# A change to a kernel

A Trainium2 kernel in raw Bass. Each change is traced through the code before it is run; then its result is given, and at the end why.

## The inputs

From the reference program:

~~~python
kernel_name = 'mk_metaformer_d4_conv_nhwc256_r4_f9f41d'
~~~

The reference program's inputs, by name, type and shape:

~~~text
x: float32 [2, 16, 16, 64]
L0_conv_in_proj_w: float32 [64, 256]
L0_conv_conv_w: float32 [128, 128, 3, 3]
L0_conv_conv_b: float32 [128]
L0_conv_xproj_w: float32 [192, 128]
L0_conv_dt_w: float32 [4, 128, 16]
L0_conv_dt_b: float32 [4, 128]
L0_conv_A_logs: float32 [4, 128, 16]
L0_conv_Ds: float32 [4, 128]
L0_conv_out_proj_w: float32 [128, 64]
L0_ffn_Wr: float32 [64, 8]
L0_ffn_br: float32 [8]
L0_ffn_ln_g: float32 [8, 64]
L0_ffn_ln_b: float32 [8, 64]
L0_ffn_W1: float32 [8, 64, 256]
L0_ffn_b1: float32 [8, 256]
L0_ffn_W2: float32 [8, 256, 64]
L0_ffn_b2: float32 [8, 64]
L1_conv_qkv_w: float32 [192, 64]
L1_conv_qkv_b: float32 [192]
L1_conv_proj_w: float32 [64, 64]
L1_conv_proj_b: float32 [64]
L1_conv_rpb: float32 [8, 13, 13]
L1_ffn_Wg: float32 [64, 8]
L1_ffn_bg: float32 [8]
L1_ffn_W1: float32 [8, 64, 256]
L1_ffn_b1: float32 [8, 256]
L1_ffn_W2: float32 [8, 256, 64]
L1_ffn_b2: float32 [8, 64]
L2_conv_W1: float32 [64, 16]
L2_conv_b1: float32 [16]
L2_conv_W2: float32 [16, 36]
L2_conv_b2: float32 [36]
L2_ffn_gate_w: float32 [64, 8]
L2_ffn_gate_b: float32 [8]
L2_ffn_w1: float32 [8, 64, 256]
L2_ffn_b1: float32 [8, 256]
L2_ffn_w2: float32 [8, 256, 64]
L2_ffn_b2: float32 [8, 64]
L3_conv_W: float32 [64, 64]
L3_ffn_gate_w: float32 [64, 16]
L3_ffn_gate_b: float32 [16]
L3_ffn_w1: float32 [16, 64, 128]
L3_ffn_w2: float32 [16, 64, 128]
L3_ffn_w3: float32 [16, 128, 64]
~~~

## The kernel

This version passes the check below. Parts that the changes do not touch are left out, as marked.

~~~python
from contextlib import ExitStack
import concourse.bass as bass
from concourse import mybir
import numpy as np
ALU = mybir.AluOpType
ACT = mybir.ActivationFunctionType
F32 = mybir.dt.float32
BF16 = mybir.dt.bfloat16
X_AXIS = mybir.AxisListType.X
P = 128
BATCH, SIDE, CH = 2, 16, 64
TOKENS = BATCH * SIDE * SIDE
TB = TOKENS // P
HALVES = P // CH
BANK = 512
BIG = 1.0e30
FLT_MAX = 3.4028234663852886e38
INNER, STATE, RANK, DIRS = 128, 16, 16, 4
TILE_CH = P // STATE
GROUPS = 4
PER_GROUP = 32 // TILE_CH
SEQ = SIDE * SIDE
PARTS = 3
PAIRS_PER_DIR = GROUPS * PER_GROUP // 2
PAIRS = DIRS * PAIRS_PER_DIR
HC_SLOTS = 4
PAD = SIDE + 2
HEADS, HEAD_CH, WIN = 8, 8, 7
KEY_ROWS = 11
KEYS = KEY_ROWS * SIDE
KEY_HALF = KEYS // 2
KEY_ROW0 = [0, 5]
UNITS = TB * HEADS
TAPS, INV_GROUPS, INV_HID = 9, 4, 16
TAP_BLOCKS = [(0, 1), (4, 5), (6, 7), (3, 2), (8,)]
CAPACITY = 80
E_OF = [8, 8, 8, 16]
HID_BLOCKS = [16, 16, 16, 16]
LN_OF_FFN = [1, 3, 5, 7]
EPS = [1e-6, 1e-5, 1e-6, 1e-5, 1e-6, 1e-5, 1e-6, 1e-5]
RING = 8
W1_CHUNKS = [(1, 0), (2, 0), (3, 0), (3, 2048)]
HC_ON_DVE = 2
WARM_NORM = [0, 23, 17, 8, 17, 17, 23, 17]
LOG_FROM = 2.0 ** -6
LOG_C2, LOG_C1, LOG_C0 = 0.32755528, -1.5263569653, 3.0529197377
def build(nc, d, out):
    ctx = ExitStack()
    with ctx:
        def sb(name, shape, dt=F32):
            return ctx.enter_context(nc.sbuf_tensor(name, shape, dt))
        def sem(name):
            return ctx.enter_context(nc.semaphore(name))
        ps = ctx.enter_context(nc.psum_tensor("ps", [P, 8, BANK], F32))
        def bank(i):
            return ps[:, i, :]
        def turn_bank(n, image):
            return bank((0, 5 if n % 2 else 1)[image])
        c32 = sb("c32", [P, C32_COLS])
        c16 = sb("c16", [P, C16_COLS], BF16)
        def k32(name):
            o, n = C32_AT[name]
            return c32[:, o:o + n]
        def k16(name):
            o, n = C16_AT[name]
            return c16[:, o:o + n]
        ident, anti, stack_i = k32("ident"), k32("anti"), k32("stack_i")
        to_scan, anti_to_scan = k32("to_scan"), k32("anti_to_scan")
        state_sum = k32("state_sum").rearrange("p (m c) -> p m c", c=32)
        tap_sum = k32("tap_sum").rearrange("p (r c) -> p r c", c=CH)
        window = k32("window").rearrange("p (q k) -> p q k", k=KEYS)
        ident16, tri16, ones16 = k16("ident"), k16("tri"), k16("ones")
        spread = k16("spread").rearrange("p (m c) -> p m c", c=P)
        spread_w = {8: k16("spread_w8").rearrange("p (m c) -> p m c", c=P),
                    16: k16("spread_w16").rearrange("p (m c) -> p m c", c=P)}
        head_mask = k32("head_mask")
        rank_of = {8: k32("rank8"), 16: k32("rank16")}
        cols = sb("cols", [P, COLS_N])
        rows = sb("rows", [P, ROWS_N])
        def col(name, i=0):
            o = COLS_AT[name][0] + i
            return cols[:, o:o + 1]
        def colv(name):
            o, n = COLS_AT[name]
            return cols[:, o:o + n]
        def row(name):
            o, n = ROWS_AT[name]
            return rows[:, o:o + n]
        x = sb("x", [P, 9, TB, CH])
        xn = sb("xn", [P, TB, HALVES * CH])
        xt = sb("xt", [P, TOKENS])
        stats = sb("stats", [P, TB, 6])
        mv = sb("mv", [P, TB, 2])
# ... lines 94 to 114 left out
        def view(at, n):
            return arena[:, at:at + n]
        u = view(0, 2048).rearrange("p (k l) -> p k l", k=DIRS)
        zs = view(2048, 512)
# ... lines 119 to 137 left out
        gated = view(2560, 512)
        hid = view(0, RING * 512).rearrange("p (r l) -> p r l", r=RING)
        wb = view(4096, 4096).rearrange("p (q l) -> p q l", q=8)
        acc = view(8192, 512)
        tmp = view(8704, 1024).rearrange("p (r l) -> p r l", r=2)
        gate = view(9728, 1024).rearrange("p (r l) -> p r l", r=2)
        w1 = sb("w1_0", [P, 16 * P])[:]
        w1_parts = {1: [view(o, 1024).bitcast(BF16) for o in (11264, 12288)],
# ... lines 146 to 166 left out
        oh16 = sb("oh16", [P, 32], BF16)
        wp = sb("wp", [P, TB, 48], BF16)
        wt = view(10752, 256).bitcast(BF16)[0:48]
        nan_a = view(11008, 256)
# ... lines 171 to 196 left out
        gated_ready, proj_ps = sem("gated_ready"), sem("proj_ps")
        logits, gap, gap_act, w_ready, wt_ps, wt_sb = (sem(n) for n in ("logits", "gap", "gap_act", "w_ready", "wt_ps", "wt_sb"))
        hid_ps, hid_ready, y_ready, wb_ps, wb_sb, comb = (sem(n) for n in ("hid_ps", "hid_ready", "y_ready", "wb_ps", "wb_sb", "comb"))
        acc_ready, out_ps, gate_ready = sem("acc_ready"), sem("out_ps"), sem("gate_ready")
        oh_ready, count_ps = sem("oh_ready"), sem("count_ps")
        bias_ready = sem("bias_ready")
# ... lines 203 to 208 left out
        def high(v2d):
            return v2d.bitcast(BF16).rearrange("p (l two) -> p l two", two=2)[:, :, 1]
        def tiles(v, n=TB):
            return v.rearrange("p (t e) -> p t e", t=n)
        def spread_last(v, n):
            return v.unsqueeze(2).to_broadcast([v.shape[0], v.shape[1], n])
        def probs_copy(eng, h, g):
            eng.wait_ge(pt_ps, 2 * h + g + 1)
            if h >= 2:
                eng.wait_ge(pv, h - 1)
            src, dst = bank(5 + g)[0:KEY_HALF], pt[:, 2 * (h % 2) + g]
            if g == 0:
                eng.activation(dst, src, ACT.Copy).then_inc(pt_sb[0], 1)
            else:
                eng.tensor_copy(dst, src).then_inc(pt_sb[1], 1)
        pt_sb = [sem("pt_sb_act"), sem("pt_sb_dve")]
        qz_ready = [sem("qz_ready_dve"), sem("qz_ready_act")]
        def columns_first(v):
            return v.rearrange("p (b h w) -> p b w h", b=2, h=SIDE)
        def grid(v):
            return v.rearrange("p (b h w) -> p b h w", b=2, h=SIDE)
        def delta_u(eng, k):
            if k:
                eng.wait_ge(u_ready, 1)
                eng.wait_ge(u_back_ready, 2)
            eng.wait_ge(delta_ready, k + 1)
            eng.tensor_tensor(dd[:, k, 1], dd[:, k, 0], u[:, k], ALU.mult).then_inc(u_made(k)[0], 1)
        def u_made(k):
            return delta_u_ready[k // 2], k % 2 + 1
        def lost(eng, k):
            eng.wait_ge(z1_ready, k + 1)
            eng.tensor_tensor(z1[k], zmax[:, k], z1[k], ALU.subtract).then_inc(lost_ready, 1)
        def log1p(eng, k):
            on = int(k > 0)
            eng.wait_ge(lost_ready, k + 1)
            eng.wait_ge(log_ready, k + 1)
            eng.tensor_tensor(z1[k], z1[k], dd[:, k, 1], ALU.add).then_inc(log1p_ready[on], 1)
        pair_tiles = [[(2 * (i % 2) + s, (i % PAIRS_PER_DIR) // 2) for s in range(2)] for i in range(PAIRS)]
        @block.sync
        def _(sp):
            def get(name, dst, src):
                sp.dma_start(dst, src).then_inc(load[name], 16)
            get("x", x[:, 0], d["x"].rearrange("(t p) c -> p t c", p=P))
            get("c32", c32[:], d["c32"])
            get("cols", cols[:], d["cols"])
            get("w_in", w_in, d["w_in"])
            get("alog", alog, d["alog"])
            get("w_xdt", w_xdt, d["w_xdt"])
            get("w_dt", w_dt, d["w_dt"])
            get("w_conv", w_conv, d["w_conv"])
            get("w_bc", w_bc[:], d["w_bc"])
            get("c16", c16[:], d["c16"])
            get("rows", rows[:], d["rows"].partition_broadcast(P))
            get("w1_0", w1[CH:P, :], d["w1_0"])
            def stack(k):
                if k == 1:
                    sp.wait_ge(lost_ready, DIRS)
                    sp.wait_ge(log_ready, DIRS)
                if k >= 2:
                    sp.wait_ge(dspread, 2 * PAIRS_PER_DIR * (k - 1))
                    sp.wait_ge(uspread, PAIRS_PER_DIR * (k - 1))
                for part in range(PARTS):
                    if part == 0:
                        sp.wait_ge(*u_made(k))
                    else:
                        sp.wait_ge(rest_ready, 2 * k + part)
                    src = dd[:, k] if part == 0 else res[:, k % 2, part - 1]
                    sp.dma_start(stk[32 * part:32 * part + 32, k % 2], src).then_inc(stacked[k % 2], 16)
            get("w_out", w_out[:], d["w_out"])
            for f in range(4):
                get(f"wr_{f}", wr[f][:], d[f"wr_{f}"])
            stack(0)
            get("w2_0", w2[0], d["w2_0"])
            get("rpb", bias[:], d["rpb"])
            stack(1)
            get("w_qk", w_qk[:], d["w_qk"])
            get("w_v", w_v[:], d["w_v"])
            get("w_pr", w_pr[:], d["w_pr"])
            stack(2)
            get("w_i1", w_i1[:], d["w_i1"])
            sp.wait_ge(w_i2_padded, 1)
            get("w_i2", w_i2[0:INV_HID + 1], d["w_i2"])
            get("w_pt", w_pt[:], d["w_pt"])
            stack(3)
            sp.wait_ge(sum_done, PAIRS // 2)
            for c, (f, first) in enumerate(W1_CHUNKS):
                if c:
                    sp.wait_ge(w_split, 2 * c)
                for half in range(2):
                    sp.dma_start(stage[CH * half:CH * half + CH], d[f"w1_{f}"][:, first:first + 2048]).then_inc(w_staged, 16)
                if f > c:
                    get(f"w2_{f}", w2[f], d[f"w2_{f}"])
            sp.wait_ge(resid, 8)
            sp.dma_start(out.rearrange("(t p) c -> p t c", p=P), x[:, 8]).then_inc(stored, 16)
            sp.wait_ge(stored, 16)
        @block.gpsimd
        def _(pool):
            def rsqrt(n):
                w = 2 if n == 1 else 1
                pool.wait_ge(var_ready, n + 1)
                pool.tensor_tensor(rstd[:, 0:w], ve[:, 0:w], mhalf[:, 0:w], ALU.pow).then_inc(rstd_ready, 1)
# ... lines 310 to 325 left out
            for i in range(PAIRS - HC_ON_DVE):
                k = i // PAIRS_PER_DIR
                if i == 0:
                    pool.wait_ge(bc_sb, 2)
                elif i % PAIRS_PER_DIR == 0:
                    pool.wait_ge(bc_sb, 2 * k + 2)
                if i >= HC_SLOTS:
# ... lines 333 to 338 left out
            def weight_rest(c, step):
                if step == 0:
                    pool.wait_ge(w_staged, 32 * (c + 1))
                else:
                    pool.wait_ge(w_split, 2 * c + 1)
                w = stage[CH:P]
                pool.tensor_tensor(w, w, high(w), ALU.subtract).then_inc(w_rest, 1)
                pool.wait_ge(w_rest, 2 * c + step + 1)
# ... lines 347 to 374 left out
        def _(act):
            act.wait_ge(xt_padded, 1)
            def turned(n):
                m = P if n % 2 else CH
                act.wait_ge(xt_ps, 2 * n + 1)
                act.activation(xt[0:m, 0:SEQ], turn_bank(n, 0)[0:m, 0:SEQ], ACT.Copy).then_inc(xt_sb[0], 1)
                if n in (3, 5, 7):
                    act.activation(x_last[CH:P, 0:SEQ], turn_bank(n, 0)[CH:P, 0:SEQ], ACT.Copy).then_inc(x_twice, 1)
                    act.wait_ge(xt_sb[1], n + 1)
                    act.activation(x_last[CH:P, SEQ:], turn_bank(n, 1)[CH:P, 0:SEQ], ACT.Copy).then_inc(x_twice, 1)
            act.preload_act_table(ACT.Silu)
            turned(0)
            act.wait_ge(z_ps, 1)
            act.activation(zs, bank(2), ACT.Silu).then_inc(zs_ready, 1)
            act.wait_ge(load["cols"], 16)
            act.wait_ge(conv_ps, 1)
            act.activation(u[:, 0], bank(3), ACT.Silu, bias=col("conv_b")).then_inc(u0_ready, 1)
            act.preload_act_table_set("natural_log_exp_and_others")
            act.wait_ge(zeroed, 3)
            act.activation(log_at[:], log_from[:], ACT.Ln, bias=1.0).then_inc(log_at_ready, 1)
            def bc_copy(q):
                act.wait_ge(bc_ps, q + 1)
                if q == 4:
                    act.wait_ge(conv_ps, 1)
                act.activation(bc[:, q // 2, q % 2], bank(7), ACT.Copy).then_inc(bc_sb, 1)
            def log_of(k):
                act.wait_ge(zmax_ready, k + 1)
                act.activation(dd[:, k, 1], zmax[:, k], ACT.Ln, bias=1.0).then_inc(log_ready, 1)
            def square(k):
                act.wait_ge(zmin_ready, k + 1)
                act.activation(z_[k], zmin[k], ACT.Square, bias=half_c1[:]).then_inc(square_ready, 1)
# ... lines 406 to 426 left out
            for i in range(PAIRS):
# ... lines 428 to 433 left out
                for s, (g, m) in enumerate(pair_tiles[i]):
                    act.wait_ge(dspread, 2 * i + s + 1)
                    q = 16 * k + PER_GROUP * g + m
                    act.activation(da[:, i % 2, s].rearrange("p (b l) -> p b l", b=2)[:, :, 1:SEQ],
                                   bank(s).rearrange("p (b l) -> p b l", b=2)[:, :, 1:SEQ],
                                   ACT.Exp, scale=aneg[:, q:q + 1]).then_inc(exp_done, 1)
                if k == 0 and ii in (0, 2, 4):
                    square(1 + ii // 2)
                if k < DIRS - 1 and ii in (3, 5):
                    bc_copy(2 * (k + 1) + (ii == 5))
            def weight_split(c, step):
                f, first = W1_CHUNKS[c]
                act.wait_ge(w_rest, 2 * c + step + 1)
                act.activation(w1_parts[f][step][:, first:first + 2048], high(stage), ACT.Copy).then_inc(w_split, 1)
            def experts(f, func):
                base, base_w = 16 * f, 4 * f
                for j in range(16):
                    act.wait_ge(hid_ps, base + j + 1)
                    if j >= RING:
                        act.wait_ge(y_ready, base_w + (j - RING) // 4 + 1)
                    p, q = divmod(j, 4)
                    blk = 4 * p + 2 * (q % 2) + q // 2
                    b1 = b1f[:, blk:blk + 1] if f == 0 else col(f"b1_{f}", blk)
                    act.activation(hid[:, j % RING], bank(1 + j % 4), func, bias=b1).then_inc(hid_ready, 1)
                    if f < 2 and j in (4, 12):
                        weight_split(f, j // 12)
                    if f == 2 and j in (1, 11):
                        weight_split(2 + j // 11, 1 - j // 11)
                    if f == 2 and j == 1:
                        act.wait_ge(gap, f + 1)
                        act.activation(ex[:, 0:32], dl[:, 0:32], ACT.Exp).then_inc(gap_act, 1)
                    if j == 2 and f < 2:
                        act.wait_ge(gap, f + 1)
                        act.activation(th[:], m2[:], ACT.Tanh, scale=-0.5).then_inc(gap_act, 1)
                    if j % 4 == 3 and j > 3:
                        weight_copy(base_w, p - 1)
                weight_copy(base_w, 3)
            def weight_copy(base_w, p):
                act.wait_ge(wb_ps, base_w + p + 1)
                act.activation(wb[:, p], bank(7), ACT.Copy).then_inc(wb_sb, 1)
# ... lines 474 to 490 left out
                act.wait_ge(negmax, h + 1)
                if h >= 4:
                    act.wait_ge(pt_ps, 2 * (h - 4) + 2)
                for unit in range(TB * h, TB * h + TB):
                    act.activation(pr[:, unit % 16], sm[:, unit % 16], ACT.Exp, bias=nmx[:, unit:unit + 1],
                                   accum_out=rsum[:, unit:unit + 1]).then_inc(prob, 1)
                if h >= 2:
                    probs_copy(act, h - 2, 0)
            probs_copy(act, HEADS - 2, 0)
            probs_copy(act, HEADS - 1, 0)
            act.wait_ge(pv, 8)
            act.activation(at[:, 1], bank(7), ACT.Copy).then_inc(at_sb, 1)
            act.preload_act_table(ACT.Gelu)
            turned(3)
            experts(1, ACT.Gelu)
            act.preload_act_table(ACT.Exp)
            turned(4)
            act.wait_ge(zeroed, 6)
            act.wait_ge(xt_sb[0], 5)
            act.wait_ge(xt_sb[1], 5)
            act.activation(xpp[0:CH, :, 1:SIDE + 1, 1:SIDE + 1],
                           xt[0:CH].rearrange("p (b h w) -> p b h w", b=2, h=SIDE), ACT.Copy).then_inc(pad_ready, 1)
            act.wait_ge(ih_ps, 1)
            act.activation(ih[0:INV_HID], bank(1)[0:INV_HID], ACT.Identity,
                           bias=col("b_i1")[0:INV_HID]).then_inc(ih_sb, 1)
            weight_split(2, 0)
            turned(5)
            experts(2, ACT.Relu)
            weight_split(3, 1)
            act.preload_act_table(ACT.Silu)
            turned(6)
            turned(7)
            for j in range(16):
                act.wait_ge(hid_ps, 48 + j + 1)
                if j >= 2:
                    act.wait_ge(hid_ready, 48 + j - 1)
                act.activation(gate[:, j % 2], bank(1 + 2 * (j % 2)), ACT.Silu).then_inc(gate_ready, 1)
                if j == 2:
                    act.wait_ge(gap, 4)
                    act.activation(th[:], m2[:], ACT.Tanh, scale=-0.5).then_inc(gap_act, 1)
                if j % 2 == 1 and j >= 5:
                    weight_copy(12, (j - 5) // 2)
            weight_copy(12, 6)
            weight_copy(12, 7)
        @block.tensor
        def _(pe):
            def keep_warm(n, b=5):
                for _ in range(n):
                    pe.matmul(bank(b), idle[:, 0:P], idle[:], start=True, stop=True)
            def turn(n):
                if n:
                    keep_warm(WARM_NORM[n])
                    turned(n - 1)
                m = P if n % 2 else CH
                for t in range(TB):
                    pe.wait_ge(ln_ready, TB * n + t + 1)
                    last = pe.transpose(turn_bank(n, t // 2)[0:m, (t % 2) * P:(t % 2 + 1) * P], xn[:, t, 0:m], ident)
                    if t % 2:
                        last.then_inc(xt_ps, 1)
            def turned(n):
                for side in range(2):
                    pe.wait_ge(xt_sb[side], n + 1)
            def got(*names):
                for n in names:
                    pe.wait_ge(load[n], 16)
            pe.wait_ge(pool_step, 2)
            keep_warm(12)
            got("c32", "alog", "w_xdt", "w_dt")
            pe.transpose(bank(4)[:, 0:64], alog, ident[0:64, 0:64]).then_inc(prep_ps, 1)
            for k in range(DIRS):
                last = pe.matmul(bank(5)[:, k * P:(k + 1) * P], w_xdt[:, k], w_dt[:, k], start=True, stop=True)
            last.then_inc(fdt_ps, 1)
            turn(0)
            got("w_in")
            turned(0)
            pe.wait_ge(xt_padded, 1)
            pe.matmul(bank(1), w_in[:, 0:INNER], xt[:], start=True, stop=True).then_inc(xi_ps, 1)
            pe.matmul(bank(2), w_in[:, INNER:], xt[:], start=True, stop=True).then_inc(z_ps, 1)
            got("w_conv")
            pe.wait_ge(xp_ready, 1)
# ... lines 571 to 577 left out
            def dts(k):
                pe.matmul(bank(k), w_fdt[:, k], u[:, 0 if k < 2 else 2], start=True, stop=True).then_inc(dts_ps, 1)
            def bc_mm(q):
                if q:
                    pe.wait_ge(bc_sb, q)
                pe.matmul(bank(7), w_bc[:, q // 2, q % 2], u[:, 0 if q < 4 else 2], start=True, stop=True).then_inc(bc_ps, 1)
            dts(0)
            dts(1)
            pe.matmul(bank(5), anti, u[:, 0], start=True, stop=True).then_inc(rev_ps, 1)
            got("w_bc")
            bc_mm(0)
# ... lines 589 to 593 left out
            for a in range(2):
                pe.matmul(bank(6), d_mix[:, a], u[:, 2 * a], start=(a == 0), stop=False, skip_group_check=True)
            bc_mm(1)
            got("w1_0", "cols")
            pe.wait_ge(zeroed, 4)
            pe.wait_ge(aexp_ready, 1)
            for blk in range(16):
                last = pe.matmul(bank(4)[:, blk:blk + 1], w1[:, blk * P:(blk + 1) * P], col("ln_b", blk // 2),
                                 start=True, stop=True)
            last.then_inc(bias_seen, 1)
            def spread_pair(i):
                k = i // PAIRS_PER_DIR
                if i % PAIRS_PER_DIR == 0:
                    pe.wait_ge(stacked[k % 2], 16 * PARTS * (k // 2 + 1))
                if i >= 2:
                    pe.wait_ge(mul_done, i - 1)
                for s, (g, m) in enumerate(pair_tiles[i]):
                    last = pe.matmul(bank(2 + 2 * (i % 2) + s), spread[0:96, m], high(stk[0:96, k % 2, g, 1]),
                                     start=True, stop=True)
                last.then_inc(uspread, 1)
                for s, (g, m) in enumerate(pair_tiles[i]):
                    if i:
                        pe.wait_ge(exp_done, 2 * (i - 1) + s + 1)
                    pe.matmul(bank(s), spread[0:96, m], high(stk[0:96, k % 2, g, 0]),
                              start=True, stop=True).then_inc(dspread, 1)
            def sum_states(q):
                for i in (2 * q, 2 * q + 1):
                    if i < PAIRS - HC_ON_DVE:
                        pe.wait_ge(hc_done, i + 1)
                    else:
                        pe.wait_ge(hc_last, i + 1 - (PAIRS - HC_ON_DVE))
                    for s, (g, m) in enumerate(pair_tiles[i]):
                        last = pe.matmul(ps[32 * g:32 * g + 32, 6, :], state_sum[:, m], hc[:, i % HC_SLOTS, s],
                                         start=False, stop=(q == PAIRS // 2 - 1), skip_group_check=True)
                last.then_inc(sum_done, 1)
            got("c16")
# ... lines 630 to 635 left out
            for i in range(PAIRS):
                k, ii = divmod(i, PAIRS_PER_DIR)
                if i + 2 < PAIRS:
                    spread_pair(i + 2)
                if i >= 3 and i % 2:
                    sum_states((i - 3) // 2)
                if k < DIRS - 1 and ii in (2, 4):
                    bc_mm(2 * (k + 1) + (ii == 4))
            pe.wait_ge(bc_sb, 2 * DIRS)
            keep_warm(6, 7)
            sum_states(PAIRS // 2 - 1)
            pe.wait_ge(gated_ready, 1)
            got("w_out")
            for t in range(TB):
                last = pe.matmul(bank(1)[:, t * CH:(t + 1) * CH], gated[:, t * P:(t + 1) * P], w_out[:], start=True, stop=True)
            last.then_inc(proj_ps, 1)
            def experts(f):
                n, e_n = LN_OF_FFN[f], E_OF[f]
                pairs = e_n // 2
                base, base_w = 16 * f, 4 * f
                got(f"wr_{f}", f"w2_{f}")
                if f == 0:
                    got("w1_0")
                else:
                    pe.wait_ge(w_split, (0, 2, 4, 8)[f])
                turn(n)
                turned(n)
                for t in range(TB):
                    last = pe.matmul(bank(7)[:, t * e_n:(t + 1) * e_n], xt[:, t * P:(t + 1) * P], wr[f][:], start=True, stop=True)
                last.then_inc(logits, 1)
                if f == 0:
                    pe.wait_ge(w1_scaled, 1)
                per = 16 // pairs
                def products(wanted):
                    for part in range(PARTS):
                        if part == 1:
                            pe.wait_ge(x_rest_ready, f)
                        if part == 2:
                            pe.wait_ge(x_last_ready, f)
                            pe.wait_ge(x_twice, 2 * f)
                        for b, blk in wanted:
                            last = pe.matmul(bank(b), w1_parts[f][part // 2][:, blk * P:(blk + 1) * P],
                                             high((xt[:], x_rest, x_last)[part]), start=(part == 0), stop=(part == PARTS - 1),
                                             skip_group_check=True)
                            if part == PARTS - 1 and (f < 3 or b % 2 == 0):
                                last.then_inc(hid_ps, 1)
                def hidden(p):
                    if f and p == 0:
                        if f < 3:
                            products([(1 + q, 2 * (q % 2) + q // 2) for q in range(4)])
                        else:
                            products([(1 + 2 * j + h, 16 * h + j) for j in range(2) for h in range(2)])
                        return
                    for q in range(per):
                        j = per * p + q
                        if f < 3:
                            if j >= 4:
                                pe.wait_ge(hid_ready, base + j - 3)
                            blk = 4 * p + 2 * (q % 2) + q // 2
                            if f:
                                products([(1 + j % 4, blk)])
                            else:
                                pe.matmul(bank(1 + j % 4), w1[:, blk * P:(blk + 1) * P], xt[:], start=True, stop=True)\
                                  .then_inc(hid_ps, 1)
                        else:
                            if j >= 2:
                                pe.wait_ge(hid_ready, base + j - 1)
                            products([(1 + 2 * (j % 2), j), (2 + 2 * (j % 2), 16 + j)])
                def down(p, between=False):
                    if p >= 2:
                        pe.wait_ge(comb, base_w + p - 1)
                    for q in range(per):
                        if between and q == per // 2:
                            weights(p)
                        j = per * p + q
                        blk = 4 * p + 2 * (q % 2) + q // 2 if f < 3 else j
                        pe.wait_ge(hid_ready, base + j + 1)
                        o = CH * (q % 2)
                        last = pe.matmul(ps[o:o + CH, 5 + p % 2, :], w2[f][:, blk], hid[:, j % RING],
                                         start=(q < 2), stop=(q >= per - 2), skip_group_check=True)
                    last.then_inc(y_ready, 1)
                def weights(p):
                    if p == 0:
                        pe.wait_ge(w_ready, f + 1)
                        for t in range(TB):
                            last = pe.transpose(bank(7).bitcast(BF16)[0:PARTS * e_n, t * P:(t + 1) * P],
                                                wp[:, t, 0:PARTS * e_n], ident16)
                        last.then_inc(wt_ps, 1)
                        pe.wait_ge(wt_sb, f + 1)
                    elif p:
                        pe.wait_ge(wb_sb, base_w + p)
                    pe.matmul(bank(7), spread_w[e_n][0:PARTS * e_n, p], wt[0:PARTS * e_n, :], start=True, stop=True).then_inc(wb_ps, 1)
                hidden(0)
                if f == 2:
                    pe.wait_ge(oh_ready, 1)
                    for t in range(TB):
                        for t2 in range(t + 1):
                            last = pe.matmul(bank(0)[:, t * 8:t * 8 + 8], tri16 if t2 == t else ones16,
                                             oh16[:, t2 * 8:t2 * 8 + 8], start=(t2 == 0), stop=(t2 == t))
                    last.then_inc(count_ps, 1)
                lag = 0 if f < 3 else 1
                for p in range(1, pairs):
                    hidden(p)
                    if p - 1 - lag >= 0:
                        down(p - 1 - lag)
                        weights(p - 1 - lag)
                for p in range(pairs - 1 - lag, pairs):
                    down(p, between=(p == pairs - 1))
                    if p < pairs - 1:
                        weights(p)
                pe.wait_ge(acc_ready, f + 1)
                for t in range(TB):
                    pe.matmul(bank(0)[:, t * CH:(t + 1) * CH], acc[:, t * P:(t + 1) * P], stack_i,
                              start=(t == 0), stop=False, skip_group_check=True)
                pe.wait_ge(comb, base_w + pairs)
                for t in range(TB):
                    last = pe.matmul(bank(0)[:, t * CH:(t + 1) * CH], tmp[:, (pairs - 1) % 2, t * P:(t + 1) * P], stack_i,
                                     start=False, stop=(t == TB - 1), skip_group_check=True)
                last.then_inc(out_ps, 1)
            experts(0)
            got("w_qk", "w_v", "w_pr")
            turn(2)
            turned(2)
            for a in range(2):
                pe.matmul(bank(1 + a), w_qk[:, a], xt[:], start=True, stop=True).then_inc(qk_ps, 1)
            for t in range(TB):
                for kb in range(2):
                    k0 = (t // 2) * SEQ + KEY_ROW0[t % 2] * SIDE + kb * KEY_HALF
                    last = pe.matmul(bank(5)[0:KEY_HALF, (2 * t + kb) * CH:(2 * t + kb + 1) * CH],
                                     xt[:, k0:k0 + KEY_HALF], w_v[:], start=True, stop=True)
            last.then_inc(v_ps, 1)
            def scores(h):
                pe.wait_ge(qz_ready[h % 2], h // 2 + 1)
                if h >= 2:
                    pe.wait_ge(masked, TB * (h - 2) + TB)
                for t in range(TB):
                    unit = TB * h + t
                    k0 = (t // 2) * SEQ + KEY_ROW0[t % 2] * SIDE
                    o = 256 * (unit % 2)
                    last = pe.matmul(bank(1 + (unit // 2) % 4)[:, o:o + KEYS], qz[:, h, t * P:(t + 1) * P],
                                     kf[:, k0:k0 + KEYS], start=True, stop=True)
                    if t % 2:
                        last.then_inc(score, 1)
            def probs_turn(h):
                pe.wait_ge(normed, h + 1)
                for g in range(2):
                    if h:
                        pe.wait_ge(pt_sb[g], h)
                    for w in range(2):
                        for kb in range(2):
                            o = (2 * w + kb) * P
                            last = pe.transpose(bank(5 + g)[0:KEY_HALF, o:o + P],
                                                pr[:, (TB * h + 2 * g + w) % 16, kb * KEY_HALF:(kb + 1) * KEY_HALF], ident)
                    last.then_inc(pt_ps, 1)
            def values(h):
                o = 32 * (h % 4)
                for g in range(2):
                    pe.wait_ge(pt_sb[g], h + 1)
                    for w in range(2):
                        t = 2 * g + w
                        for kb in range(2):
                            last = pe.matmul(ps[o:o + 32, 7 * (h // 4), t * P:(t + 1) * P],
                                             vz[:, 2 * t + kb, h], pt[:, 2 * (h % 2) + g, (2 * w + kb) * P:(2 * w + kb + 1) * P],
                                             start=(kb == 0), stop=(kb == 1))
                last.then_inc(pv, 1)
# ... lines 801 to 821 left out
            turned(4)
            pe.matmul(bank(1)[0:INV_HID], w_i1[:], xt[:], start=True, stop=True).then_inc(ih_ps, 1)
            keep_warm(4)
            pe.wait_ge(ih_sb, 1)
            for r in range(5):
                m = P if r < 4 else CH
                pe.matmul(bank(2 + r)[0:m], w_i2[:, r, 0:m], ih, start=True, stop=True).then_inc(wq_ps, 1)
            keep_warm(8, 1)
            pe.wait_ge(prod_ready, 5)
# ... lines 831 to 840 left out
            for t in range(TB):
                last = pe.matmul(bank(1)[:, t * CH:(t + 1) * CH], xt[:, t * P:(t + 1) * P], w_pt[:], start=True, stop=True)
            last.then_inc(proj_ps, 1)
            experts(3)
        @block.vector
        def _(dve):
            steps = [0]
            def mark(ins):
                steps[0] += 1
                ins.then_inc(dve_step, 1)
            def settle():
                dve.wait_ge(dve_step, steps[0])
            def link(ins):
                mark(ins)
                settle()
# ... lines 856 to 906 left out
            dve.tensor_copy(grid(u[:, 2]), columns_first(u[:, 0])).then_inc(u_ready, 1)
            def part(k, r):
                if k >= 2 and r == 0:
                    dve.wait_ge(stacked[k % 2], 16 * PARTS)
                if r == 0:
                    dve.wait_ge(*u_made(k))
                else:
                    dve.wait_ge(rest_ready, 2 * k + 1)
                src = (dd[:, k] if r == 0 else res[:, k % 2, 0]).rearrange("p v l -> p (v l)")
                dve.tensor_tensor(res[:, k % 2, r].rearrange("p v l -> p (v l)"), src, high(src), ALU.subtract)\
                   .then_inc(rest_ready, 1)
            def bounded(k):
                dve.wait_ge(z_ready, k + 1)
                dve.tensor_scalar(zmax[:, k], z_[k], LOG_FROM, None, ALU.max).then_inc(zmax_ready, 1)
                dve.tensor_scalar(zmin[k], z_[k], LOG_FROM, None, ALU.min).then_inc(zmin_ready, 1)
                dve.wait_ge(zmax_ready, k + 1)
                dve.tensor_scalar(z1[k], zmax[:, k], 1.0, -1.0, ALU.add, ALU.add).then_inc(z1_ready, 1)
            def small_log(k):
                if k:
                    dve.wait_ge(square_ready, k)
                    link(dve.scalar_tensor_tensor(out=z_[k], in0=z_[k], scalar=LOG_C0 - LOG_C1 ** 2 / 4, in1=zmin[k],
                                                  op0=ALU.add, op1=ALU.mult))
                    return
                dve.wait_ge(zmin_ready, 1)
                link(dve.scalar_tensor_tensor(out=z_[0], in0=zmin[0], scalar=LOG_C1, in1=zmin[0],
                                              op0=ALU.add, op1=ALU.mult))
                link(dve.scalar_tensor_tensor(out=z_[0], in0=z_[0], scalar=LOG_C0, in1=zmin[0],
                                              op0=ALU.add, op1=ALU.mult))
            def delta(k):
                dve.wait_ge(log1p_ready[k > 0], max(k, 1))
                dve.wait_ge(relu_ready, k + 1)
                dve.wait_ge(log_at_ready, 1)
                link(dve.scalar_tensor_tensor(out=z1[k], in0=z1[k], scalar=log_at[:], in1=dd[:, k, 0],
                                              op0=ALU.subtract, op1=ALU.add))
                dve.scalar_tensor_tensor(out=dd[:, k, 0], in0=z_[k], scalar=LOG_C2, in1=z1[k],
                                         op0=ALU.mult, op1=ALU.add).then_inc(delta_ready, 1)
# ... lines 943 to 946 left out
            delta_u(dve, 0)
            part(0, 0)
            part(0, 1)
            for k in range(1, DIRS):
                bounded(k)
            dve.wait_ge(bias_seen, 1)
            dve.tensor_tensor(b1f[:], bank(4)[:, 0:16], colv("b1_0"), ALU.add).then_inc(b1f_ready, 1)
            def times_b(i):
                dve.wait_ge(uspread, i + 1)
                if i % PAIRS_PER_DIR == 0:
                    dve.wait_ge(bc_sb, 2 * (i // PAIRS_PER_DIR) + 1)
                b_all = bc[:, i // PAIRS_PER_DIR, 0].unsqueeze(1).to_broadcast([P, 2, 2 * SEQ])
                if i >= 4:
                    dve.wait_ge(hc_done, i - 3)
                dve.tensor_tensor(states[i % 4], ps[:, 2 + 2 * (i % 2):4 + 2 * (i % 2), :], b_all, ALU.mult).then_inc(mul_done, 1)
            times_b(0)
            for i in range(PAIRS):
# ... lines 964 to 973 left out
                if k < DIRS - 1:
# ... lines 975 to 977 left out
                    if ii == 1:
                        if k == 0:
                            delta_u(dve, 1)
                        part(k + 1, 0)
                    if ii == 2:
                        part(k + 1, 1)
                    if k == 0 and ii in (5, 6):
                        small_log(ii // 2)
                        delta(ii // 2)
# ... lines 987 to 994 left out
            def add(n, src, sem_, count):
                dve.wait_ge(sem_, count)
                dve.tensor_tensor(x[:, n + 1], x[:, n], src.rearrange("p (t c) -> p t c", t=TB), ALU.add)\
                   .then_inc(resid, 1)
            add(0, bank(1)[:, 0:TB * CH], proj_ps, 1)
            def split_input(f):
                dve.wait_ge(xt_sb[0], LN_OF_FFN[f] + 1)
                dve.wait_ge(xt_sb[1], LN_OF_FFN[f] + 1)
                dve.tensor_tensor(x_rest, xt[:], high(xt[:]), ALU.subtract).then_inc(x_rest_ready, 1)
                dve.wait_ge(x_rest_ready, f)
                dve.tensor_tensor(x_last[0:CH], x_rest[0:CH], high(x_rest[0:CH]), ALU.subtract).then_inc(x_last_ready, 1)
            def gate_muls(f, *blocks):
                if f == 3:
                    for j in blocks:
                        gate_mul(j)
            def router(f):
                e_n = E_OF[f]
                n = TB * e_n
                dve.wait_ge(load["rows"], 16)
                dve.wait_ge(logits, f + 1)
                link(dve.tensor_tensor(lg[:, 0:n], bank(7)[:, 0:n], row(f"br_{f}"), ALU.add))
                link(dve.tensor_reduce(m1[:], tiles(lg[:, 0:n]), X_AXIS, ALU.max))
                link(dve.tensor_tensor(tiles(dl[:, 0:n]), tiles(lg[:, 0:n]), spread_last(m1[:], e_n), ALU.subtract))
                link(dve.scalar_tensor_tensor(out=c1[:, 0:n], in0=dl[:, 0:n], scalar=0.0, in1=rank_of[e_n],
                                              op0=ALU.is_ge, op1=ALU.mult))
                link(dve.tensor_reduce(i1[:], tiles(c1[:, 0:n]), X_AXIS, ALU.max))
                gate_muls(f, 0, 1)
                if f == 2:
                    dve.tensor_tensor(tiles(oh16[:]), tiles(c1[:, 0:n]), spread_last(i1[:], e_n), ALU.is_equal)\
                       .then_inc(oh_ready, 1)
                link(dve.tensor_tensor(tiles(oh1[:, 0:n]), tiles(c1[:, 0:n]), spread_last(i1[:], e_n), ALU.is_equal))
                if f == 2:
                    dve.sem_inc(gap, 1)
                    dve.wait_ge(gap_act, 3)
                    link(dve.tensor_reduce(m2[:], tiles(ex[:, 0:n]), X_AXIS, ALU.add))
                    link(dve.reciprocal(i2[:], m2[:]))
                    dve.wait_ge(count_ps, 1)
                    link(dve.scalar_tensor_tensor(out=c2[:, 0:n], in0=bank(0)[:, 0:n], scalar=float(CAPACITY), in1=oh1[:, 0:n],
                                                  op0=ALU.is_le, op1=ALU.mult))
                    link(dve.tensor_tensor(tiles(ww[:, 0:n]), tiles(c2[:, 0:n]), spread_last(i2[:], e_n), ALU.mult))
                else:
                    link(dve.scalar_tensor_tensor(out=d2[:, 0:n], in0=oh1[:, 0:n], scalar=-BIG, in1=dl[:, 0:n],
                                                  op0=ALU.mult, op1=ALU.add))
                    dve.tensor_reduce(m2[:], tiles(d2[:, 0:n]), X_AXIS, ALU.max).then_inc(gap, 1)
                    dve.wait_ge(gap, f + 1)
                    link(dve.tensor_tensor(tiles(g2[:, 0:n]), tiles(d2[:, 0:n]), spread_last(m2[:], e_n), ALU.is_ge))
                    link(dve.tensor_tensor(c2[:, 0:n], g2[:, 0:n], rank_of[e_n], ALU.mult))
                    link(dve.tensor_reduce(i2[:], tiles(c2[:, 0:n]), X_AXIS, ALU.max))
                    link(dve.tensor_tensor(tiles(oh2[:, 0:n]), tiles(c2[:, 0:n]), spread_last(i2[:], e_n), ALU.is_equal))
                    gate_muls(f, 2, 3)
                    dve.wait_ge(gap_act, f + 1)
                    mark(dve.tensor_scalar(wa[:], th[:], 0.5, 0.5, ALU.mult, ALU.add))
                    link(dve.tensor_scalar(wc[:], th[:], -0.5, 0.5, ALU.mult, ALU.add))
                    mark(dve.tensor_tensor(tiles(wr1[:, 0:n]), tiles(oh1[:, 0:n]), spread_last(wa[:], e_n), ALU.mult))
                    link(dve.tensor_tensor(tiles(wr2[:, 0:n]), tiles(oh2[:, 0:n]), spread_last(wc[:], e_n), ALU.mult))
                    link(dve.tensor_tensor(ww[:, 0:n], wr1[:, 0:n], wr2[:, 0:n], ALU.add))
                w3 = tiles(ww[:, 0:n])
                r3 = tiles(wr1[:, 0:n])
                link(dve.tensor_copy(wp[:, :, 0:e_n], w3))
                link(dve.tensor_tensor(r3, w3, wp[:, :, 0:e_n], ALU.subtract))
                link(dve.tensor_copy(wp[:, :, e_n:2 * e_n], r3))
                dve.tensor_tensor(wp[:, :, 2 * e_n:3 * e_n], r3, wp[:, :, e_n:2 * e_n], ALU.subtract).then_inc(w_ready, 1)
                dve.wait_ge(wt_ps, f + 1)
                dve.tensor_copy(wt[0:PARTS * e_n, :], bank(7).bitcast(BF16)[0:PARTS * e_n, 0:TOKENS]).then_inc(wt_sb, 1)
            def combine(f, p):
                base_w, pairs = 4 * f, E_OF[f] // 2
                dve.wait_ge(wb_sb, base_w + p + 1)
                dve.wait_ge(y_ready, base_w + p + 1)
                o = acc if p == 0 else tmp[:, p % 2]
                b2 = col(f"b2_{f}", p) if f < 3 else 0.0
                dve.scalar_tensor_tensor(out=o, in0=bank(5 + p % 2), scalar=b2, in1=wb[:, p],
                                         op0=ALU.add, op1=ALU.mult).then_inc(comb, 1)
                if 0 < p < pairs - 1:
                    dve.wait_ge(comb, base_w + p + 1)
                    last = dve.tensor_tensor(acc, acc, tmp[:, p % 2], ALU.add)
                    if p == pairs - 2:
                        last.then_inc(acc_ready, 1)
                    else:
                        link(last)
            def finish(f):
                n = LN_OF_FFN[f]
                if f < 2 or f == 3:
                    add(n, bank(0)[:, 0:TB * CH], out_ps, f + 1)
                    return
                dve.wait_ge(out_ps, f + 1)
                y = bank(0)[:, 0:TB * CH]
                mark(dve.tensor_scalar(nan_a, y, FLT_MAX, 1.0e4, ALU.is_gt, ALU.mult))
                mark(dve.tensor_scalar(nan_b, y, -FLT_MAX, -1.0e4, ALU.is_lt, ALU.mult))
                link(dve.tensor_scalar(finite, y, 0.0, 0.0, ALU.mult, ALU.is_equal))
                link(dve.tensor_tensor(nan_a, nan_a, nan_b, ALU.add))
                link(dve.copy_predicated(nan_a, finite, y))
                dve.tensor_tensor(x[:, n + 1], x[:, n], nan_a.rearrange("p (t c) -> p t c", t=TB), ALU.add).then_inc(resid, 1)
# ... lines 1087 to 1106 left out
            def inverse_sums(h):
                dve.wait_ge(prob, TB * h + TB)
                dve.reciprocal(rrec[:, TB * h:TB * h + TB], rsum[:, TB * h:TB * h + TB]).then_inc(inverse, 1)
# ... lines 1110 to 1135 left out
            router(1)
            for p in range(4):
                combine(1, p)
            finish(1)
            norm(4)
            dve.wait_ge(xt_sb[0], 5)
            dve.wait_ge(xt_sb[1], 5)
            dve.wait_ge(zeroed, 6)
            dve.tensor_copy(xpp[CH:P, :, 1:SIDE + 1, 0:SIDE],
                            xt[0:CH].rearrange("p (b h w) -> p b h w", b=2, h=SIDE)).then_inc(pad_ready, 1)
            dve.wait_ge(pad_ready, 2)
            for r, taps in enumerate(TAP_BLOCKS):
                dve.wait_ge(wq_ps, r + 1)
                whole = len(taps) == 2 and taps[1] == taps[0] + 1
                for half, tap in enumerate(taps[:1] if whole else taps):
                    dy, dx = divmod(tap, 3)
                    rows_ = slice(0, P) if whole else slice(CH * half, CH * half + CH)
                    dx -= half
                    last = dve.tensor_tensor(grid(prod[rows_, r]), grid(bank(2 + r)[rows_]),
                                             xpp[rows_, :, dy:dy + SIDE, dx:dx + SIDE], ALU.mult)
                last.then_inc(prod_ready, 1)
            add(4, bank(7)[:, 0:256], inv_ps, 1)
            norm(5)
            split_input(2)
            router(2)
            for p in range(4):
                combine(2, p)
            finish(2)
            norm(6)
            add(6, bank(1)[:, 0:256], proj_ps, 2)
            norm(7)
            split_input(3)
            def gate_mul(j):
                dve.wait_ge(gate_ready, j + 1)
                if j >= RING:
                    dve.wait_ge(y_ready, 12 + (j - RING) // 2 + 1)
                dve.tensor_tensor(hid[:, j % RING], gate[:, j % 2], bank(2 + 2 * (j % 2)), ALU.mult).then_inc(hid_ready, 1)
            router(3)
            for p in range(8):
                if p < 6:
                    gate_mul(2 * p + 4)
                    gate_mul(2 * p + 5)
                combine(3, p)
            finish(3)
def _places(sizes):
    at, o = {}, 0
    for n, s in sizes:
        at[n] = (o, s)
        o += s
    return at, o
C32_AT, C32_COLS = _places([("ident", P), ("anti", P), ("to_scan", P), ("anti_to_scan", P), ("stack_i", CH), ("state_sum", PER_GROUP * 32),
                            ("tap_sum", 5 * CH), ("window", 2 * KEYS), ("head_mask", HEADS), ("rank8", TB * 8), ("rank16", TB * 16)])
C16_AT, C16_COLS = _places([("ident", P), ("tri", P), ("ones", P), ("spread", PER_GROUP * P),
                            ("spread_w8", 4 * P), ("spread_w16", 8 * P)])
COLS_AT, COLS_N = _places([("conv_b", 1), ("dt_b", 4), ("ds", 4), ("b1_0", 16), ("b1_1", 16), ("b1_2", 16),
                           ("b2_0", 4), ("b2_1", 4), ("b2_2", 4), ("q_b", 1), ("k_b", 1), ("b_i1", 1),
                           ("ln_g", 8), ("ln_b", 8)])
ROWS_AT, ROWS_N = _places([("br_0", 32), ("br_1", 32), ("br_2", 32), ("br_3", 64), ("v_b", CH), ("pr_b", CH)])
LOADS = ["x", "c32", "c16", "cols", "rows", "w_in", "alog", "w_xdt", "w_dt", "w_conv", "w_bc", "w_out", "rpb",
         "w_qk", "w_v", "w_pr", "w_i1", "w_i2", "w_pt"] + [f"{a}_{f}" for a in ("w1", "w2", "wr") for f in range(4)]
ARENA = 27136 + (HC_SLOTS + 2) * 1024
def scan_order():
    i = np.arange(INNER)
    return GROUPS * (i % 32) + i // 32
def tap_rows():
    rows = np.full((5, P), -1)
    for r, taps in enumerate(TAP_BLOCKS):
        for half, tap in enumerate(taps):
            rows[r, CH * half:CH * half + CH] = tap * CH + np.arange(CH)
    return rows
def constants():
    c = {n: np.zeros((P, s), np.float32) for n, (_, s) in C32_AT.items()}
    i = np.arange(P)
    c["ident"][:] = np.eye(P)
    c["anti"][:] = np.eye(P)[::-1]
    c["to_scan"][scan_order(), i] = 1
    c["anti_to_scan"][P - 1 - scan_order(), i] = 1
    c["stack_i"][:] = np.tile(np.eye(CH), (2, 1))
# ... lines 1214 to 1229 left out
    c["rank8"][:] = np.tile(8 - np.arange(8), TB)
    c["rank16"][:] = np.tile(16 - np.arange(16), TB)
# ... lines 1232 to 1235 left out
    for m in range(PER_GROUP):
        for part in range(PARTS):
            for ch in range(TILE_CH):
                o = m * P + ch * STATE
                h["spread"][32 * part + TILE_CH * m + ch, o:o + STATE] = 1
    for e_n in (8, 16):
        for p in range(e_n // 2):
            for part in range(PARTS):
                for half in range(2):
                    o = p * P + CH * half
                    h[f"spread_w{e_n}"][part * e_n + 2 * p + half, o:o + CH] = 1
    return np.concatenate(list(c.values()), 1), np.concatenate(list(h.values()), 1).astype(mybir.dt.np(BF16))
def lay_out(a):
    def rows_to(w, n=P):
        return np.concatenate([w, np.zeros((n - w.shape[0], *w.shape[1:]), w.dtype)], 0)
    o = {}
    o["c32"], o["c16"] = constants()
# ... lines 1253 to 1260 left out
    o["w_bc"] = np.stack([np.stack([np.tile(xproj[half * (k // 2) + 2 * RANK + 2 * STATE * v + STATE * (k % 2):][:STATE].T, (1, TILE_CH))
# ... lines 1262 to 1282 left out
    o["w_qk"] = rows_to(np.stack([np.tile(qkv[CH * w:CH * (w + 1)].T, (1, 2)) for w in range(2)], 1))
# ... lines 1284 to 1301 left out
    c["q_b"][:, 0], c["k_b"][:, 0] = np.tile(qkv_b[0:CH], 2), np.tile(qkv_b[CH:2 * CH], 2)
# ... lines 1303 to 1306 left out
    r = [np.tile(a[n], TB) for n in ("L0_ffn_br", "L1_ffn_bg", "L2_ffn_gate_b", "L3_ffn_gate_b")]
    o["rows"] = np.concatenate([*r, qkv_b[2 * CH:], a["L1_conv_proj_b"]])
    return {n: np.ascontiguousarray(v) for n, v in o.items()}
def kernel(**inputs):
    import concourse.bacc as bacc
    from concourse.bass_utils import run_bass_kernel_spmd
    arrays = lay_out({n: np.asarray(v) for n, v in inputs.items()})
    nc = bacc.Bacc("TRN2", target_bir_lowering=False, num_devices=1)
    d = {n: nc.dram_tensor("in_" + n, v.shape, mybir.dt.from_np(v.dtype), kind="ExternalInput").ap()
         for n, v in arrays.items()}
    out = nc.dram_tensor("out", (TOKENS, CH), F32, kind="ExternalOutput").ap()
    build(nc, d, out)
    r = run_bass_kernel_spmd(nc, [{"in_" + n: v for n, v in arrays.items()}], core_ids=[0])
    return r.results[0]["out"].reshape(BATCH, SIDE, SIDE, CH)
~~~

## The check

Each version is built for the chip and then run in the instruction-level simulator with its race detector on. The run must end, and the outputs must be finite and agree with the reference within bounds. A version can fail by a data race, a semaphore race, a deadlock, NaN or inf, wrong values, a read of memory that it has not written, or a refusal by the build. The simulator fills memory that was never written with NaN and refuses most reads of bytes that still belong to an earlier tile. The race detector takes semaphore waits and drains, with what follows from them, as order. Queue order serves between TensorE's matmuls and transposes, except in the row-tile case below; on another engine it does not order a compute instruction's write after an earlier compute instruction's read, whatever the distance. It also counts as data races, when nothing orders them, two engines on one PSUM bank and 32-partition quadrant, reads included; two matmuls from different row tiles of one tiling mode into one bank and quadrant; and two Pool instructions in which different Q7 cores both read or both write the same 16 partitions, the cores being counted from each operand's start partition. A wait on an engine's compute instruction covers its earlier compute instructions. Most reads of SBUF or PSUM bytes last written under another tensor's name are refused, padding included.

## Change 1, to the kernel above

~~~diff
--- before.py
+++ after.py
@@ -41,6 +41,7 @@
 RING = 8
 W1_CHUNKS = [(1, 0), (2, 0), (3, 0), (3, 2048)]
 HC_ON_DVE = 2
+GM = 7
 WARM_NORM = [0, 23, 17, 8, 17, 17, 23, 17]
 LOG_FROM = 2.0 ** -6
 LOG_C2, LOG_C1, LOG_C0 = 0.32755528, -1.5263569653, 3.0529197377
@@ -528,10 +529,10 @@
                 if j == 2:
                     act.wait_ge(gap, 4)
                     act.activation(th[:], m2[:], ACT.Tanh, scale=-0.5).then_inc(gap_act, 1)
-                if j % 2 == 1 and j >= 5:
-                    weight_copy(12, (j - 5) // 2)
-            weight_copy(12, 6)
-            weight_copy(12, 7)
+                if j % 2 == 1 and j >= 7:
+                    weight_copy(12, (j - 7) // 2)
+            for p in range(5, 8):
+                weight_copy(12, p)
         @block.tensor
         def _(pe):
             def keep_warm(n, b=5):
@@ -738,11 +739,13 @@
                     hidden(p)
                     if p - 1 - lag >= 0:
                         down(p - 1 - lag)
-                        weights(p - 1 - lag)
-                for p in range(pairs - 1 - lag, pairs):
-                    down(p, between=(p == pairs - 1))
-                    if p < pairs - 1:
-                        weights(p)
+                    if p - 1 - 2 * lag >= 0:
+                        weights(p - 1 - 2 * lag)
+                if f == 3:
+                    weights(pairs - 3)
+                    down(pairs - 2)
+                    weights(pairs - 2)
+                down(pairs - 1, between=True)
                 pe.wait_ge(acc_ready, f + 1)
                 for t in range(TB):
                     pe.matmul(bank(0)[:, t * CH:(t + 1) * CH], acc[:, t * P:(t + 1) * P], stack_i,
@@ -1171,10 +1174,9 @@
                     dve.wait_ge(y_ready, 12 + (j - RING) // 2 + 1)
                 dve.tensor_tensor(hid[:, j % RING], gate[:, j % 2], bank(2 + 2 * (j % 2)), ALU.mult).then_inc(hid_ready, 1)
             router(3)
+            gate_muls(3, *range(4, GM))
             for p in range(8):
-                if p < 6:
-                    gate_mul(2 * p + 4)
-                    gate_mul(2 * p + 5)
+                gate_muls(3, *range(GM + 2 * p, min(GM + 2 * p + 2, 16)))
                 combine(3, p)
             finish(3)
 def _places(sizes):
~~~

### Trace

1. The diff, hunk by hunk.
   - The constant `GM = 7` is added.
   - ACT's silu loop, `weight_copy(12, ...)`: the in-loop copies start at j = 7 instead of j = 5, and three copies (p = 5, 6, 7) follow the loop. This touches `wb`, bank 7, `wb_ps` and `wb_sb`.
   - PE `experts(f)`: `weights` lags `down` by a further `lag`, and the tail is unrolled. This touches banks 5, 6 and 7, and `wt_ps`, `wt_sb`, `wb_ps`, `comb` and `y_ready`.
   - DVE after `router(3)`: `gate_muls(3, *range(4, GM))`, then two gate blocks per combine starting from 7. This touches the `hid` slots, `gate`, banks 2 and 4, and `hid_ready`.

2. Does the PE hunk alter f < 3? There `lag = 0`, pairs = 4 and p runs 1 to 3. The calls are `down(p-1)` and `weights(p-1-0)`, with the same guard `p-1 >= 0`. The tail skips the `f == 3` branch and calls `down(3, between=True)`. The earlier code ran `range(3, 4)` with `between=True` and no trailing weights, so the instruction sequence for f = 0, 1 and 2 is identical.

3. PE order for f = 3: pairs = 8, per = 16 // 8 = 2, lag = 1, base = 48, base_w = 12.
   - `hidden(0)` issues the products of j = 0, 1.
   - p = 1: `hidden(1)`.
   - p = 2: `hidden(2)`, `down(0)`; the guard `2 - 1 - 2 = -1` gives no weights.
   - p = 3: `hidden(3)`, `down(1)`, `weights(0)`.
   - p = 4: `hidden(4)`, `down(2)`, `weights(1)`.
   - p = 7: `hidden(7)`, `down(5)`, `weights(4)`.
   - Tail: `weights(5)`, `down(6)`, `weights(6)`, then `down(7)` with `weights(7)` between its two matmuls.
   Each p in 0..7 gets exactly one `weights`, in ascending order. Before the change `weights(0)` came in trip p = 2, after `down(0)` and before `hidden(3)`. It now comes after `hidden(3)`.

4. DVE gate blocks. `router(3)` issues `gate_muls(f, 0, 1)` and `gate_muls(f, 2, 3)`, so blocks 0 to 3. After it come 4, 5, 6. Then p = 0 gives 7, 8; p = 1 gives 9, 10; p = 3 gives 13, 14; p = 4 gives `range(15, 16)`, block 15; p = 5 gives `range(17, 16)`, which is empty. All 16 blocks appear once. `gate_mul` is defined before `router(3)` is called, so the names resolve.

5. Can PE pass `hidden(3)` before DVE leaves `router(3)`? This matters because the router itself waits on `weights(0)`. Its last lines are `dve.wait_ge(wt_ps, f + 1)` and the copy into `wt` with `.then_inc(wt_sb, 1)`. With f = 3 the wait is for `wt_ps >= 4`. In the printed code the only increment of `wt_ps` is `last.then_inc(wt_ps, 1)` in `weights(0)`, once per f. Three have come from f = 0, 1, 2, so the fourth needs PE to reach `weights(0)` of f = 3.

6. The waits before that point, with numbers. `hid_ready` starts f = 3 at 48: the ACT loop `experts` increments it 16 times for each of f = 0, 1, 2. In `hidden(p)` at f = 3 the line is `if j >= 2: pe.wait_ge(hid_ready, base + j - 1)`.
   - `hidden(1)`: j = 2 waits for 49 and j = 3 for 50, met by gate blocks 0 and 1.
   - `hidden(2)`: j = 4 waits for 51 and j = 5 for 52, met by blocks 2 and 3.
   - `down(0)`: j = 0, 1 wait for 49 and 50, met; p < 2, so there is no `comb` wait.
   - `hidden(3)`: j = 6 waits for 53, which needs gate block 4.
   Gate block 4 is issued by `gate_muls(3, *range(4, GM))`, which stands after `router(3)` on the DVE queue.

7. Are blocks 0 to 3 themselves reachable inside the router? Blocks 2 and 3 need `gate_ready` 3 and 4, which need the ACT silus of j = 2, 3 and therefore the PE products of `hidden(1)`, which wait only for blocks 0 and 1. ACT at j = 2 then waits for `gap` 4, which the router raises before `gate_muls(f, 2, 3)`; the silu of j = 3 and the Tanh follow. So DVE does get as far as the `wt_ps` wait, with `hid_ready` at 52.

8. The cycle: PE holds at `wait_ge(hid_ready, 53)` in `hidden(3)`. DVE holds at `wait_ge(wt_ps, 4)` in `router(3)`, ahead of block 4. The increment that frees DVE lies behind PE's wait, and the one that frees PE lies behind DVE's wait. Could another engine raise either? The printed ACT code increments `hid_ready` only in its `experts`, already counted in the 48, and Pool has no printed increment of it. ACT processes j = 4 and 5 and then stops at j = 6 on `hid_ps` 55, which needs the products PE has not issued. The Trainium skill's architecture page gives each engine its own instruction stream, joined only by semaphores, so nothing lets PE skip ahead.

   In the earlier order `weights(0)` followed waits of at most 52, so the router could finish. That is exactly the margin the added lag removes.

9. The remaining places, briefly. ACT's copies: j = 7, 9, 11, 13, 15 give p = 0 to 4, then 5, 6, 7 after the loop, eight in all. `down(6)` waits for `comb` 17 and `down(7)` for 18, matching combines 4 and 5. Block 8 reuses `hid` slot 0 under `y_ready` 13, which is `down(0)`. No new operand shape, bank or allocation appears. These counts close, but none of them is reached past the stall.

10. Weighing: the stall in step 8 depends on no timing, because every schedule brings PE to 53 with only 52 available. Gate block 4 and `weights(0)` each wait for the other, and no earlier race or wrong value was found on the changed lines. The left-out lines (norm, the PE part before `experts(3)`) lie outside these loops. The forecast is a run that ends in deadlock in the last expert layer.

Verdict before the run: it deadlocks (chance of passing: 2 in 100).

### Result

The version deadlocked.

~~~text
DeadlockException: Deadlock detected!
simulate(): machine quiescent with 18 timeline(s) still parked — deadlock:
  Core 0: DVE waits for PE, PE waits for DVE.
  Core 0: DVE is stuck at I-3394 (TensorCopy, kernel.py:1061): wt_ps (Sem203) is 3 and must be >= 4. PE I-2362 (Matmult, kernel.py:722) would add 1, but comes 19 instructions after I-2335, where PE is stuck.
  Core 0: PE is stuck at I-2335 (Matmult, k
~~~

## Why change 1 failed

Another version passed the same check. Against the failing version (the hunks that bear on the fault; 5 others are left out):

~~~diff
--- before.py
+++ after.py
@@ -699,10 +699,12 @@
                                 pe.matmul(bank(1 + j % 4), w1[:, blk * P:(blk + 1) * P], xt[:], start=True, stop=True)\
                                   .then_inc(hid_ps, 1)
                         else:
-                            if j >= 2:
+                            if j > 2:
                                 pe.wait_ge(hid_ready, base + j - 1)
-                            products([(1 + 2 * (j % 2), j), (2 + 2 * (j % 2), 16 + j)])
+                            products([(gate_bank(j), j), (gate_bank(j) + 1, 16 + j)])
                 def down(p, between=False):
+                    if p == 0:
+                        weights_turn()
                     if p >= 2:
                         pe.wait_ge(comb, base_w + p - 1)
                     for q in range(per):
@@ -715,15 +717,16 @@
                         last = pe.matmul(ps[o:o + CH, 5 + p % 2, :], w2[f][:, blk], hid[:, j % RING],
                                          start=(q < 2), stop=(q >= per - 2), skip_group_check=True)
                     last.then_inc(y_ready, 1)
+                def weights_turn():
+                    pe.wait_ge(w_ready, f + 1)
+                    for t in range(TB):
+                        last = pe.transpose(bank(7).bitcast(BF16)[0:PARTS * e_n, t * P:(t + 1) * P],
+                                            wp[:, t, 0:PARTS * e_n], ident16)
+                    last.then_inc(wt_ps, 1)
                 def weights(p):
                     if p == 0:
-                        pe.wait_ge(w_ready, f + 1)
-                        for t in range(TB):
-                            last = pe.transpose(bank(7).bitcast(BF16)[0:PARTS * e_n, t * P:(t + 1) * P],
-                                                wp[:, t, 0:PARTS * e_n], ident16)
-                        last.then_inc(wt_ps, 1)
                         pe.wait_ge(wt_sb, f + 1)
-                    elif p:
+                    else:
                         pe.wait_ge(wb_sb, base_w + p)
                     pe.matmul(bank(7), spread_w[e_n][0:PARTS * e_n, p], wt[0:PARTS * e_n, :], start=True, stop=True).then_inc(wb_ps, 1)
                 hidden(0)
@@ -739,13 +742,11 @@
                     hidden(p)
                     if p - 1 - lag >= 0:
                         down(p - 1 - lag)
-                    if p - 1 - 2 * lag >= 0:
-                        weights(p - 1 - 2 * lag)
-                if f == 3:
-                    weights(pairs - 3)
-                    down(pairs - 2)
-                    weights(pairs - 2)
-                down(pairs - 1, between=True)
+                        weights(p - 1 - lag)
+                for p in range(pairs - 1 - lag, pairs):
+                    down(p, between=(p == pairs - 1))
+                    if p < pairs - 1:
+                        weights(p)
                 pe.wait_ge(acc_ready, f + 1)
                 for t in range(TB):
                     pe.matmul(bank(0)[:, t * CH:(t + 1) * CH], acc[:, t * P:(t + 1) * P], stack_i,
~~~

The rule comes from the code, and the message confirms it: DVE raises gate block 4's `hid_ready` only after `router(3)` returns. That router ends in `dve.wait_ge(wt_ps, f + 1)`, which needs 4.

The fourth increment is `last.then_inc(wt_ps, 1)` inside PE's `weights(0)`. The change guarded it with `if p - 1 - 2 * lag >= 0`. With lag = 1, `weights(0)` first runs in trip p = 3, after `hidden(3)`. There j = 6 waits for `hid_ready` 48 + 6 - 1 = 53, while router blocks 0 to 3 give 52. The message shows DVE at `wt_ps` 3, short of 4, and the Matmult that would add 1 lying behind the one where PE is stuck. Its text is cut before PE's semaphore, so 53 is the likely count.

In the repair, `weights(p - 1 - lag)` puts `weights(0)` back in trip p = 2. `down(0)` also begins with `weights_turn()`, so the transposes precede `hidden(3)`, behind waits of at most 52. By the code either move alone breaks the cycle (not run); it is a cure. The original kernel's `weights(p - 1 - lag)` gave the same protection.

A chip would hang too (not run): the Trainium skill's architecture page gives each engine its own stream joined by semaphores, and its hang guide names unsatisfiable waits.

The trace in hindsight. Step 8 decided it, from the counts in steps 5 and 6: `weights(0)` of the last layer sits behind a wait of 53, while DVE can give only 52 before it needs that call. The message's pair, DVE on `wt_ps` 3 against 4 and PE ahead of its increment, settles the doubt raised in step 5. Step 8 searched for another `hid_ready` increment in printed lines only, though parts of the ACT and Pool code are left out; the deadlock is consistent with there being none. Step 9's later counts were not reached by the run.

To carry over. When a software-pipeline change delays a PE call that also releases another engine, recount every wait now ahead of that call. Check that the other engine can satisfy each one before it reaches its own wait on the call.
